# A change to a kernel

A Trainium2 kernel in raw Bass. Each change is traced through the code before it is run; then its result is given, and at the end why.

## The inputs

The reference program's inputs, by name, type and shape:

~~~text
x: float32 [4, 32, 32, 768]
L0_conv_Wqkv: float32 [768, 2304]
L0_conv_Wproj: float32 [768, 768]
L0_conv_bproj: float32 [768]
L0_conv_rel_pos_h: float32 [63, 64]
L0_conv_rel_pos_w: float32 [63, 64]
L1_conv_qkv_w: float32 [768, 2304]
L1_conv_qkv_b: float32 [2304]
L1_conv_proj_w: float32 [768, 768]
L1_conv_proj_b: float32 [768]
L1_conv_rel_pos_h: float32 [95, 64]
L1_conv_rel_pos_w: float32 [95, 64]
~~~

## The kernel

This version passes the check below. Parts that the changes do not touch are left out, as marked.

~~~python
from contextlib import ExitStack
import concourse.bass as bass
from concourse import mybir
F32 = mybir.dt.float32
F32R = mybir.dt.float32r
ALU = mybir.AluOpType
ACT = mybir.ActivationFunctionType
AX_X = mybir.AxisListType.X
P = 128
LAYERS, B, HW, C = 2, 4, 32, 768
S = HW * HW
HEADS, HD = 12, 64
PAIRS = HEADS // 2
CT = C // P
TT = S // P
GROUPS = 32
HALF = 512
WC = 256
QKV_CHUNKS, PROJ_CHUNKS = 3 * C // WC, C // WC
CHUNKS = QKV_CHUNKS + PROJ_CHUNKS
OFFS = 2 * HW - 1
SCALE = HD ** -0.5
EPS = 1e-5
STEPS = 8
AHEAD = 2
ORDER = ["SSV2V", "SSV3V", "SS4VV", "S5SVV", "6SSVV7", "SSVRV", "VVSS0", "SSVV1"]
TAKES = [[2], [3], [4], [5, 6], [7], [], [0], [1]]
RECIPS = 2 * 16 * (PAIRS - 1) + 16
V_PLACE = (0, 1, 2, 3, 0, 3)
ROW_AT = 5
def two_layers(nc, x, wqkv, wproj, qk_bias, v_bias, proj_bias, rel, code, ident, member, member_t,
               state):
    with ExitStack() as ctx:
        def sb(name, shape, dt=F32):
            return ctx.enter_context(nc.sbuf_tensor(name, shape, dt))
        def sem(name):
            return ctx.enter_context(nc.semaphore(name))
        sums_dram = nc.dram_tensor("sums_scratch", (LAYERS * B, HEADS, S), F32, kind="Internal").ap()
        recips_dram = nc.dram_tensor("recips_scratch", (LAYERS * B, HEADS, S), F32, kind="Internal").ap()
        qa = [sb("q_even", [P, CT, S]), sb("q_odd", [P, CT, S])]
        xT = qa[0]
        attn = qa[0]
        k32 = sb("k32", [P, CT, S])
        recip = k32
        v32 = sb("v32", [P, TT, C])
        resid = v32
        qT = v32[:, :, :].rearrange("p t c -> p (t c)").rearrange("p (m s) -> p m s", m=CT)
        wraw = sb("wraw", [P, 2, CT, WC])
        p32 = sb("p32", [P, 2, S])
        xin = qa[1][:, :, :].rearrange("p m s -> p (m s)").rearrange("p (t c) -> p t c", t=TT)
        sumrow = sb("sumrow", [P, S])
        codes = sb("codes", [P, S])
        idt = sb("idt", [P, P])
        tab = sb("tab", [P, 2, OFFS])
        qkb = sb("qkb", [P, 2 * CT])
        rowb = sb("rowb", [P, C])
# ... lines 57 to 68 left out
        k32_flat = k32[:, :, :].rearrange("p m s -> p (m s)")
        by_row = k32_flat[:, 0:HW * 96].rearrange("p (a n) -> p a n", n=96)
        by_col = [k32_flat[:, HW * 96:].rearrange("p (a n) -> p a n", n=P),
                  sumrow[:, :].rearrange("p (a n) -> p a n", n=P)]
        def windows(e, kind, first, count):
            base = tab[own[e], kind, first:first + 1]
            return bass.AP(tensor=base.tensor, offset=base.offset, ap=[list(base.ap[0]), [1, count], [1, HW]])
        R = sb("R", [P, 18 * S], F32R)
        def rtile(i):
            return R[:, i * S:(i + 1) * S]
# ... lines 79 to 84 left out
        def wsplit(slot, low):
            o = (0 if slot else 15 * S) + low * CT * WC
            return R[:, o:o + CT * WC].rearrange("p (k n) -> p k n", k=CT)
        own = [slice(0, HD), slice(HD, P)]
        other = [slice(HD, P), slice(0, HD)]
        first_other = [HD, 0]
        ps = ctx.enter_context(nc.psum_tensor("ps", [P, 8, HALF], F32))
        def D(i):
            return ps[:, 2 * i:2 * i + 2, :].rearrange("p a n -> p (a n)")
        consts = sem("consts")
        small = sem("small")
# ... lines 96 to 115 left out
        ws_ready = sem("ws_ready")
        mt_done = sem("mt_done")
        mt_act = sem("mt_act")
        mt_dve = sem("mt_dve")
        rel_done = sem("rel_done")
        rel_act = sem("rel_act")
        rel_dve = sem("rel_dve")
        v_done = sem("v_done")
        v_evac = sem("v_evac")
# ... lines 125 to 139 left out
        lo_ready = sem("lo_ready")
        pv_done = sem("pv_done")
        out_taken = sem("out_taken")
        sum_taken = sem("sum_taken")
        sum_stored = [sem("sum_stored0"), sem("sum_stored1")]
        rs_loaded = sem("rs_loaded")
        rs_ready = sem("rs_ready")
        rs_stored = sem("rs_stored")
        recip_loaded = sem("recip_loaded")
        an_ready = sem("an_ready")
        ah_ready = sem("ah_ready")
        al_pool = sem("al_pool")
        al_dve = sem("al_dve")
        v_dead = sem("v_dead")
        y_dead = sem("y_dead")
        xb_ready = sem("xb_ready")
        y_done = sem("y_done")
        y_evac = sem("y_evac")
        stored = sem("stored")
        block = ctx.enter_context(nc.Block())
        def rel_out(op, ps, dst, r, base, on_act):
            at = 2 * (r % (HW // 2))
            by_row = r < HW // 2
            q = base + (0 if by_row else HW)
            grid = dst[q:q + HW, :, :].rearrange("p m (h w) -> p m h w", h=HW)
            if by_row:
                out = grid[:, :, at:at + 2, :].rearrange("p m a w -> p a m w")
            else:
                out = grid[:, :, :, at:at + 2].rearrange("p m h a -> p a m h")
            in_ = ps[q:q + HW, r % 8, 0:2 * CT * HW].rearrange("p (a m w) -> p a m w", a=2, m=CT)
            return op(out, in_, ACT.Copy) if on_act else op(out, in_)
        @block.sync
        def _(sp):
            for dst, src in ((idt, ident), (codes, code), (memb, member), (membt, member_t)):
                sp.dma_start(dst[tuple([slice(None)] * len(dst.shape))], src).then_inc(consts, 16)
            sp.dma_start(xin, x[0].rearrange("(t p) c -> p t c", p=P)).then_inc(x_loaded, 16)
            def load_chunk(n, layer, j):
                sp.wait_ge(ws_ready, CHUNKS * n + j + 1)
                sp.sem_inc(gate, 1)
                w, c0 = (wqkv, j * WC) if j < QKV_CHUNKS else (wproj, (j - QKV_CHUNKS) * WC)
                src = w[bass.ds(layer, 1), :, c0:c0 + WC].rearrange("a (k p) n -> p (a k) n", p=P)
                sp.dma_start(wraw[:, j % 2, :, :], src).then_inc(w_loaded[j % 2], 16)
            load_chunk(0, 0, 0)
            load_chunk(0, 0, 1)
            sp.dma_start(state[0:B], x).then_inc(copied, 16)
            with sp.Fori(0, LAYERS * B) as lb:
                layer = lb // B
                sp.dma_start(tab[:, :, :], rel[bass.ds(layer, 1)].rearrange("a p r n -> p (a r) n")).then_inc(small, 16)
                sp.dma_start(qkb[:, :], qk_bias[bass.ds(layer, 1)].rearrange("a p m -> p (a m)")).then_inc(small, 16)
                sp.dma_start(rowb[:, :], v_bias[bass.ds(layer, 1)].to_broadcast([P, C])).then_inc(rowb_loaded, 16)
                for j in range(2, QKV_CHUNKS):
                    load_chunk(lb, layer, j)
                sp.wait_ge(v_evac, CT * (lb + 1))
                sp.sem_inc(gate, 1)
                sp.dma_start(rowb[:, :], proj_bias[bass.ds(layer, 1)].to_broadcast([P, C])).then_inc(rowb_loaded, 16)
                load_chunk(lb, layer, QKV_CHUNKS)
                load_chunk(lb, layer, QKV_CHUNKS + 1)
                with sp.Fori(0, PAIRS - 1) as p:
                    for e in range(2):
# ... lines 199 to 201 left out
                        sp.dma_start(sums_dram[bass.ds(lb, 1), bass.ds(2 * p + e, 1), :].rearrange("a h s -> (a h) s"),
                                     sumrow[r:r + 1, :]).then_inc(sum_stored[e], 16)
                    for e in range(2):
                        sp.wait_ge(sum_stored[e], 16 * ((PAIRS - e) * lb + p) + 32)
                        sp.sem_inc(gate, 1)
                    sp.dma_start(rs[:, :], sums_dram[bass.ds(lb, 1), bass.ds(2 * p, 2)].rearrange("a h s -> (a h s)").rearrange("(p n) -> p n", p=P)).then_inc(rs_loaded, 16)
# ... lines 208 to 217 left out
                sp.sem_inc(gate, 1)
                sp.dma_start(sums_dram[bass.ds(lb, 1), h], sumrow[HD:HD + 1, :]).then_inc(sum_stored[0], 16)
                sp.wait_ge(sum_stored[0], 16 * PAIRS * (lb + 1) + 16)
                sp.sem_inc(gate, 1)
                sp.dma_start(rs[:, 0:S // P], sums_dram[bass.ds(lb, 1), h].rearrange("a s -> (a s)").rearrange("(p n) -> p n", p=P)).then_inc(rs_loaded, 16)
# ... lines 223 to 238 left out
        def _(pe):
            def three(out, a, b, first, last):
                pe.matmul(out, a[0], b[0], start=first, stop=False)
                pe.matmul(out, a[0], b[1], start=False, stop=False)
                return pe.matmul(out, a[1], b[0], start=False, stop=last)
            def transposed_weights_tile(slot, m, dst, image):
                cols = slice(m * P, (m + 1) * P)
                for half in range(2):
                    toks = slice(half * HALF, (half + 1) * HALF)
                    for k in range(CT):
                        if image is not None and half == 0:
                            pe.wait_ge(xs_ready, CT * image + k + 1)
                        last = three(dst[:, toks], (wsplit(slot, 0)[:, k, cols], wsplit(slot, 1)[:, k, cols]),
                                     (xh[k][:, toks], xl[k][:, toks]), k == 0, k == CT - 1)
                return last
            def token_group(slot, half, k, dst):
                for i in range(4):
                    toks = slice((4 * half + i) * P, (4 * half + i + 1) * P)
                    last = three(dst[:, i * WC:(i + 1) * WC], (xh[k][:, toks], xl[k][:, toks]),
                                 (wsplit(slot, 0)[:, k, :], wsplit(slot, 1)[:, k, :]),
                                 k == 0 and i % 2 == 0, k == CT - 1 and i % 2 == 1)
                return last
            def max_tile(e, n, j, first=False):
                if j == 0:
                    pe.wait_ge(qh_ready, n + 1)
                    pe.wait_ge(kh_ready, n + 1)
                    if not first:
                        pe.wait_ge(row_ready, n)
                elif not first:
                    pe.wait_ge(max_taken, STEPS * n + j)
                elif j >= 2:
                    pe.wait_ge(max_taken, STEPS * n + j - 1)
                dst = D(1) if first and j % 2 else D(2)
                for half in range(2):
                    ks = slice(half * HALF, (half + 1) * HALF)
                    last = pe.matmul(dst[:, ks], Qh[e][:, j * P:(j + 1) * P], Kh[e][:, ks], start=True, stop=True)
                last.then_inc(max_done, 1)
            def max_row(e, n):
                pe.wait_ge(max_taken, STEPS * (n + 1))
                pe.matmul(ps[0:TT, 4, 0:P], nmax[:, e, :], idt[:, :], start=True, stop=True).then_inc(row_done, 1)
            def scores(e, n, u, s, i, guarded=True):
                if i == 0 and u == 0:
                    pe.wait_ge(low_ready, 2 * (n + 1))
                    pe.wait_ge(q3_ready, n + 1)
                    pe.wait_ge(row_ready, n + 1)
                if i == 0 and guarded:
                    pe.wait_ge(probs_ready, 2 * s - 2)
                qs = slice(u // 4 * HALF, (u // 4 + 1) * HALF)
                kt = 2 * (u % 4) + i
                ks = slice(kt * P, (kt + 1) * P)
                out = D(u % 2)[:, i * HALF:(i + 1) * HALF]
                pe.matmul(out, K3[e][:, ks], Q3[e][:, qs], start=True, stop=False)
                pe.matmul(out, Kh[e][:, ks], Ql[e][:, qs], start=False, stop=False)
                last = pe.matmul(out, Kh[e][:, ks], Qh[e][:, qs], start=False, stop=True)
                if i == 1:
                    last.then_inc(sc_done, 1)
            def values(e, n, u, s, i):
                half = u // 4
                if i == 0:
# ... lines 298 to 302 left out
                    pe.wait_ge(lo_ready, s + 3)
                out = ps[:, 6 + half, :]
                kt = 2 * (u % 4) + i
                cols = slice(i * HALF, (i + 1) * HALF)
                pe.matmul(out, V1[e][:, kt, :], Pl[u % 2][:, cols], start=(u % 4 == 0 and i == 0), stop=False)
                pe.matmul(out, V0[e][:, kt, :], Ph[u % 2][:, cols], start=False, stop=False)
                last = pe.matmul(out, V1[e][:, kt, :], Ph[u % 2][:, cols], start=False, stop=(u % 4 == 3 and i == 1))
                if i == 1:
                    last.then_inc(pv_done, 1)
            def pair(g, last_pair):
                for t in range(2 * STEPS):
                    e, u = t // STEPS, t % STEPS
                    n, s = 2 * g + e, 2 * STEPS * g + t
                    ahead = 2 if u > ROW_AT else 1
                    parts = {"S": 0, "V": 0}
                    for what in ORDER[u]:
                        if what == "V":
                            values(e, n, u, s, parts["V"])
                        elif what == "S":
                            if not (last_pair and t + AHEAD >= 2 * STEPS):
                                scores((t + AHEAD) // STEPS % 2, 2 * g + (t + AHEAD) // STEPS, (t + AHEAD) % STEPS,
                                       s + AHEAD, parts["S"])
                        elif last_pair and e + ahead > 1:
                            continue
                        elif what == "R":
                            max_row(1 - e, n + 1)
                        else:
                            max_tile((e + ahead) % 2, n + ahead, int(what))
                        if what in parts:
                            parts[what] += 1
            def transposes(n, c, after_attention=True):
                if c == 0:
                    pe.wait_ge(x_loaded, 16 * (n + 1))
                if c == 1 and after_attention:
                    pe.wait_ge(out_taken, 2 * HEADS * n + 2)
                    pe.wait_ge(sum_taken, 2 * HEADS * n + 2)
                if c >= 2:
                    pe.wait_ge(xt_ready, CT * n + c - 1)
                for t in range(TT):
                    last = pe.transpose(D(2 + c % 2)[:, t * P:(t + 1) * P], xin[:, t, c * P:(c + 1) * P], idt[:, :])
                last.then_inc(tr_done, 1)
            def group_sums(n, value):
                if value == 0:
                    pe.wait_ge(xt_ready, CT * (n + 1))
                    pe.wait_ge(aggr_ready, CT * (n + 1))
                else:
                    pe.wait_ge(norm_dve, 7 * n + 5)
                for c in range(CT):
                    moving = cvar[:, c:c + 1] if value else mv[:, c, 0:1]
                    last = pe.matmul(ps[0:GROUPS, 4 + 2 * value, 0:1], memb[:, c, :], moving, start=(c == 0), stop=(c == CT - 1))
                last.then_inc(norm_pe, 1)
            def group_spread(n, value):
                if value == 0:
                    pe.wait_ge(norm_dve, 7 * n + 1)
                else:
                    pe.wait_ge(norm_pool, n + 1)
                for c in range(CT):
                    last = pe.matmul(ps[:, 5 + 2 * value, c:c + 1], membt[:, c, :], gstat[:, 2 * value:2 * value + 1], start=True, stop=True)
                last.then_inc(norm_pe, 1)
            pe.wait_ge(consts, 64)
            for c in range(CT):
                transposes(0, c, after_attention=False)
            for value in range(2):
                group_sums(0, value)
                group_spread(0, value)
            with pe.Fori(0, LAYERS * B) as lb:
                def qk_tile(m):
                    if m % 2 == 0:
                        pe.wait_ge(ws_ready, CHUNKS * lb + m // 2 + 3)
                    last = transposed_weights_tile(m // 2 % 2, m % 2, D(m % 4), lb if m == 0 else None)
                    last.then_inc(mt_done, 1)
                for m in range(CT):
                    if m < 2:
                        pe.wait_ge(y_evac, CT * lb + m + 1)
                    if m >= 4:
                        pe.wait_ge(mt_act, CT * lb + m - 3)
                        pe.wait_ge(mt_dve, 3 * CT * lb + 2 * (m - 3))
                    qk_tile(m)
                pe.wait_ge(mt_act, CT * (lb + 1))
                pe.wait_ge(mt_dve, 3 * CT * lb + 2 * CT)
                pe.wait_ge(tab_ready, 6 * (lb + 1))
                grid = qT.rearrange("p m (h w) -> p m h w", h=HW)
                for r in range(HW):
                    if r >= 8:
                        pe.wait_ge(rel_act, HW * lb + r - 7)
                        pe.wait_ge(rel_dve, HW * lb + r - 7)
                    for i in range(2):
                        at = 2 * (r % (HW // 2)) + i
                        back = HW - 1 - at
                        if r < HW // 2:
                            moving, table = grid[:, :, at, :], by_row[:, back, :]
                        else:
                            moving, table = grid[:, :, :, at], by_col[back // 24][:, back % 24, :]
                        M = table.shape[-1]
                        last = pe.matmul(ps[0:M, r % 8, i * CT * HW:(i + 1) * CT * HW].rearrange("p (m w) -> p m w", m=CT),
                                         table, moving, start=True, stop=True)
                    last.then_inc(rel_done, 1)
                pe.wait_ge(rel_act, HW * (lb + 1))
                pe.wait_ge(rel_dve, HW * (lb + 1))
                for m in range(CT, 2 * CT):
                    if m >= CT + 4:
                        pe.wait_ge(mt_dve, 3 * CT * lb + 2 * CT + m - CT - 3)
                    qk_tile(m)
                n0 = HEADS * lb
                pe.wait_ge(mt_dve, 3 * CT * (lb + 1))
                for j in range(CT, QKV_CHUNKS):
                    pe.wait_ge(ws_ready, CHUNKS * lb + j + 3)
                    for half in range(2):
                        d = 2 * (j - CT) + half
                        if d >= 4:
                            pe.wait_ge(v_evac, CT * lb + (1 if d == 4 else 4))
                        for k in range(CT):
                            last = token_group(j % 2, half, k, D(V_PLACE[d]))
                            if d == 5:
                                last.then_inc(v_dead, 1)
                            if d == 4 and k < 4:
                                if k == 0:
                                    pe.wait_ge(v_evac, CT * lb + 3)
                                max_tile(0, n0, 2 * k, first=True)
                                max_tile(0, n0, 2 * k + 1, first=True)
                            if d == 5 and k == 1:
                                max_row(0, n0)
                        if d < 5:
                            last.then_inc(v_done, 1)
                pe.wait_ge(fill_dve, 4 * lb + 2)
                for u in range(AHEAD):
                    for i in range(2):
                        scores(0, n0, u, None, i, guarded=False)
                for j in range(2):
                    max_tile(1, n0 + 1, j)
                pe.wait_ge(v_evac, CT * (lb + 1))
                pe.sem_inc(gate, 1)
                with pe.Fori(0, PAIRS - 1) as p:
                    pair(PAIRS * lb + p, False)
                pair(PAIRS * lb + PAIRS - 1, True)
                pe.wait_ge(probs_ready, 4 * STEPS * PAIRS * (lb + 1))
                n = lb + 1
                between = {(0, 1): lambda: transposes(n, 0), (0, 5): lambda: transposes(n, 1),
                           (1, 1): lambda: transposes(n, 2), (1, 3): lambda: transposes(n, 3),
                           (1, 5): lambda: transposes(n, 4), (2, 1): lambda: transposes(n, 5),
                           (2, 4): lambda: group_sums(n, 0), (3, 0): lambda: group_spread(n, 0),
                           (3, 2): lambda: group_sums(n, 1), (3, 5): lambda: group_spread(n, 1)}
                for d in range(CT):
                    j, half = QKV_CHUNKS + d // 2, d % 2
                    if half == 0:
                        pe.wait_ge(ws_ready, CHUNKS * lb + j + 3)
                    if d >= 2:
                        pe.wait_ge(y_evac, CT * lb + d + 1)
                    for k in range(CT):
                        if d == 0 and k == 0:
                            pe.wait_ge(al_pool, 2 * (lb + 1))
                        if d == 0 and k >= 2:
                            pe.wait_ge(al_dve, 5 * lb + k - 1)
                        if d == 1 and k == CT - 1:
                            pe.wait_ge(al_dve, 5 * (lb + 1))
                        last = token_group(j % 2, half, k, D(half))
                        if d == CT - 1:
# ... lines 460 to 465 left out
        def _(act):
            def copy(out, in_):
                return act.activation(out, in_, ACT.Copy)
            def w_high(n, j):
                act.wait_ge(w_loaded[j % 2], 16 * (CHUNKS // 2 * n + j // 2 + 1))
                copy(wsplit(j % 2, 0), wraw[:, j % 2, :, :]).then_inc(wh_ready, 1)
            def x_out(n, c):
                act.wait_ge(tr_done, CT * n + c + 1)
                copy(xT[:, c, :], D(2 + c % 2)).then_inc(xt_ready, 1)
            def key_high(e, pr):
                copy(Kh[e][own[e], :], k32[own[e], bass.ds(pr, 1), :].rearrange("p a s -> p (a s)")).then_inc(kh_ready, 1)
            def query_copy(e, pr):
                copy(Q3[e][own[e], :], qa[e][own[e], bass.ds(pr, 1), :].rearrange("p a s -> p (a s)")).then_inc(q3_ready, 1)
            def split_v(e, pr):
                copy(V1[e][:, :, own[e]], v32[:, :, bass.ds(pr * P + e * HD, HD)]).then_inc(v1_ready, 1)
            def exps(u, s):
                act.wait_ge(sc_done, s + 1)
                act.wait_ge(lo_ready, s + 1)
                act.activation(p32[:, u % 2, :], D(u % 2), ACT.Exp).then_inc(probs_ready, 1)
                act.wait_ge(pv_done, s + 1)
                act.activation(Ph[u % 2], D(u % 2), ACT.Exp).then_inc(probs_ready, 1)
            def out_half(e, pr, s, half):
                act.wait_ge(pv_done, s + 3)
                copy(attn[own[e], bass.ds(pr, 1), half * HALF:(half + 1) * HALF].rearrange("p a s -> p (a s)"),
                     ps[own[e], 6 + half, :]).then_inc(out_taken, 1)
            def attn_high(c, toks=slice(None)):
                copy(xh[c][:, toks], attn[:, c, toks]).then_inc(ah_ready, 1)
            def x_high(n, k):
                act.wait_ge(xn_ready, CT * n + k + 1)
                copy(xh[k], xT[:, k, :]).then_inc(xh_ready, 1)
            def pair(lb, p, last_pair):
                g = PAIRS * lb + p
                for t in range(2 * STEPS):
                    e, u = t // STEPS, t % STEPS
                    n, s = 2 * g + e, 2 * STEPS * g + t
                    if not (last_pair and t + AHEAD >= 2 * STEPS):
                        exps((t + AHEAD) % STEPS, s + AHEAD)
                    if u % 4 == 3 and not (last_pair and e == 1):
                        out_half(e, p, s, u // 4)
                    if u == 1 and not (last_pair and e == 1):
                        act.wait_ge(pv_done, STEPS * n + 2)
                        split_v(1 - e, p + e)
                    if u == ROW_AT and not last_pair:
                        act.wait_ge(sc_done, STEPS * (n + 1))
                        key_high(e, p + 1)
                    if u == 2 and not (last_pair and e == 1):
                        act.wait_ge(sc_done, STEPS * n)
                        query_copy(1 - e, p + e)
                    if last_pair and t == 3:
                        act.wait_ge(q3_ready, HEADS * (lb + 1))
                        act.wait_ge(low_ready, 2 * HEADS * (lb + 1))
                        act.wait_ge(copied, 16)
                        act.dma_start(xin, state[bass.ds(lb + 1, 1)].rearrange("a (t p) c -> p (a t) c", p=P)).then_inc(x_loaded, 16)
                        act.wait_ge(v0_ready, HEADS * (lb + 1))
                        act.dma_start(resid[:, :, :], state[bass.ds(lb, 1)].rearrange("a (t p) c -> p (a t) c", p=P)).then_inc(resid_loaded, 16)
                    if last_pair and t == 7:
                        act.wait_ge(sc_done, STEPS * (n + 1))
                        act.wait_ge(an_ready, PAIRS * lb + 4)
                        attn_high(0)
                        w_high(lb, QKV_CHUNKS)
                    if last_pair and t == 9:
                        act.wait_ge(pv_done, STEPS * n + 2)
                        attn_high(1)
                    if last_pair and t in (14, 15):
                        act.wait_ge(sc_done, STEPS * (n + 1))
                        if t == 15:
                            act.wait_ge(an_ready, PAIRS * lb + 5)
                        attn_high(t - 12)
            for c in range(CT):
                x_out(0, c)
            w_high(0, 0)
            for k in range(CT):
                x_high(0, k)
            with act.Fori(0, LAYERS * B) as lb:
                act.wait_ge(y_dead, CT * lb + 1)
                w_high(lb, 1)
                act.wait_ge(small, 32 * (lb + 1))
                act.wait_ge(tab_zero, 2 * (lb + 1))
                for e, at_row, at_col in ((0, 64, 96), (1, 0, 32)):
                    for dst, at, first in ((by_row, at_row, 0), (by_col[0], at_col, 0), (by_col[1], at_col, 24)):
                        kind, count = int(dst is not by_row), dst.shape[1]
                        copy(dst[own[e], :, at:at + HW], windows(e, kind, first, count)).then_inc(tab_ready, 1)
                for m in range(CT):
                    act.wait_ge(mt_done, 2 * CT * lb + m + 1)
                    if m == 0:
                        act.wait_ge(stored, 16 * lb + 16)
                    act.activation(qT[:, m, :], D(m % 4), ACT.Identity, bias=qkb[:, m:m + 1]).then_inc(mt_act, 1)
                    if m % 2:
                        w_high(lb, m // 2 + 2)
                for r in range(HW):
                    act.wait_ge(rel_done, HW * lb + r + 1)
                    rel_out(act.activation, ps, qa[1], r, 0, True).then_inc(rel_act, 1)
                for m in range(CT + 1, 2 * CT, 2):
                    act.wait_ge(mt_done, 2 * CT * lb + m + 1)
# ... lines 560 to 573 left out
                with act.Fori(0, PAIRS - 1) as p:
                    pair(lb, p, False)
                pair(lb, PAIRS - 1, True)
                attn_high(4)
                act.wait_ge(pv_done, 2 * STEPS * PAIRS * (lb + 1) + 2)
                act.wait_ge(an_ready, PAIRS * (lb + 1))
                act.wait_ge(out_taken, 2 * HEADS * (lb + 1) + 1)
                attn_high(5, slice(0, HALF))
                w_high(lb, QKV_CHUNKS + 1)
                act.wait_ge(out_taken, 2 * HEADS * (lb + 1) + 2)
                attn_high(5, slice(HALF, S))
                act.wait_ge(al_pool, 2 * (lb + 1))
                x_out(lb + 1, 0)
# ... lines 587 to 598 left out
        def _(dve):
            for ring, free in ((ws_ready, 2), (lo_ready, 2), (pv_done, 2), (out_taken, 2), (sum_taken, 2),
                               (y_dead, 1), (y_evac, 2), (stored, 16), (sum_stored[0], 16), (sum_stored[1], 16)):
                dve.sem_inc(ring, free)
            def max_take(e, n, j, first=False):
                dve.wait_ge(max_done, STEPS * n + j + 1)
                dve.tensor_reduce(nmax[:, e, j:j + 1], D(1) if first and j % 2 else D(2), AX_X, ALU.max, negate=True).then_inc(max_taken, 1)
            def low(u, s):
                dve.wait_ge(probs_ready, 2 * (s + 1))
                dve.wait_ge(pv_done, s + 1)
                dve.tensor_tensor(Pl[u % 2], p32[:, u % 2, :], Ph[u % 2], ALU.subtract).then_inc(lo_ready, 1)
            def query_high(e, pr):
                dve.tensor_copy(Qh[e], qa[e][:, bass.ds(pr, 1), :].rearrange("p a s -> p (a s)")).then_inc(qh_ready, 1)
            def row(e, n):
                dve.wait_ge(row_done, n + 1)
                r = first_other[e]
                dve.tensor_tensor(Q3[e][r:r + TT, :].rearrange("p (t q) -> p t q", t=TT),
                                  ps[0:TT, 4:5, 0:P].to_broadcast([TT, TT, P]),
                                  codes[0:TT, :].rearrange("p (t q) -> p t q", t=TT), ALU.mult).then_inc(row_ready, 1)
            def sum_half(e, g, s, half):
                dve.wait_ge(pv_done, s + 3)
                if half == 0:
                    dve.wait_ge(sum_stored[e], 16 * g + 16)
                r = first_other[e]
                dve.tensor_copy(sumrow[r:r + 1, half * HALF:(half + 1) * HALF], ps[r:r + 1, 6 + half, :]).then_inc(sum_taken, 1)
            def invert_row(lb, a, b, last=False):
                e = 1
                half = a // HALF
                inverse = dve.reciprocal(sumrow[own[e], a:b], ps[other[e], 6 + half, a - half * HALF:b - half * HALF])
                if last:
                    inverse.then_inc(sum_taken, 1)
            def norm_half(lb, half):
                e = 1
                cols = slice(half * HALF, (half + 1) * HALF)
                dve.wait_ge(sum_taken, 2 * HEADS * (lb + 1) + half + 1)
                dve.tensor_tensor(attn[own[e], PAIRS - 1, cols], ps[own[e], 6 + half, :], sumrow[own[e], cols],
                                  ALU.mult).then_inc(out_taken, 1)
            def attn_low(lb, c, count, toks=slice(None)):
                dve.wait_ge(ah_ready, 7 * lb + count)
                dve.tensor_tensor(xl[c][:, toks], attn[:, c, toks], xh[c][:, toks], ALU.subtract).then_inc(al_dve, 1)
            def recips(lb, count, cols):
                dve.wait_ge(rs_loaded, 16 * (PAIRS * lb + count))
                dve.reciprocal(rs[:, cols], rs[:, cols]).then_inc(rs_ready, 1)
            def pair(lb, p, last_pair, first_pair=False):
                g = PAIRS * lb + p
                for t in range(2 * STEPS):
                    e, u = t // STEPS, t % STEPS
                    n, s = 2 * g + e, 2 * STEPS * g + t
                    if u == ROW_AT and e == 0 and first_pair:
                        dve.wait_ge(fill_done, 4 * lb + 1)
                    if u == ROW_AT and not (last_pair and e == 1):
                        row(1 - e, n + 1)
                    if u == ROW_AT and not last_pair:
                        dve.wait_ge(sc_done, STEPS * (n + 1))
                        query_high(e, p + 1)
                    ahead = 2 if u > ROW_AT else 1
                    if not (last_pair and e + ahead > 1):
                        for j in TAKES[u]:
                            max_take((e + ahead) % 2, n + ahead, j)
                    if last_pair and t in (12, 13):
                        if t == 12:
                            dve.wait_ge(pv_done, s + 2)
                            dve.wait_ge(sum_stored[0], 16 * PAIRS * (lb + 1) + 16)
                        for i in range(2):
                            a = (2 * (t - 12) + i) * HALF // 4
                            invert_row(lb, a, a + HALF // 4, last=a + HALF // 4 == HALF)
                    if u == 6 and not (last_pair and e == 1):
                        sum_half(e, (PAIRS - e) * lb + p, s - 3, 0)
                    if not (last_pair and t + AHEAD >= 2 * STEPS):
                        low((t + AHEAD) % STEPS, s + AHEAD)
                    if u == 7 and not (last_pair and e == 1):
                        sum_half(e, (PAIRS - e) * lb + p, s, 1)
                    if t == 4 and not first_pair:
                        recips(lb, p, slice(None))
                    if last_pair and t == 11:
                        recips(lb, PAIRS, slice(0, S // P))
                    if last_pair and t == 14:
                        norm_half(lb, 0)
                    if last_pair and t == 15:
                        attn_low(lb, 2, 3)
            def x_stats(n, c):
                dve.wait_ge(xt_ready, CT * n + c + 1)
                for half in range(2):
                    dve.bn_stats(stats[:, c, 6 * half:6 * half + 6], xT[:, c, half * HALF:(half + 1) * HALF]).then_inc(stat_ready, 1)
            def x_aggregate(n):
                dve.wait_ge(stat_ready, 2 * CT * (n + 1))
                dve.sem_inc(gate, 1)
                for c in range(CT):
                    dve.bn_aggr(mv[:, c, :], stats[:, c, :]).then_inc(aggr_ready, 1)
            def means_in(n):
                dve.wait_ge(norm_pe, 4 * n + 1)
                dve.tensor_copy(gstat[:, 0:1], ps[0:GROUPS, 4, 0:1]).then_inc(norm_dve, 1)
            def deviations(n):
                dve.wait_ge(norm_pe, 4 * n + 2)
                dve.tensor_copy(cmean[:, :], ps[:, 5, 0:CT]).then_inc(norm_dve, 1)
                dve.wait_ge(norm_dve, 7 * n + 2)
                dve.tensor_tensor(dev[:, :], mv[:, :, 0], cmean[:, :], ALU.subtract).then_inc(norm_dve, 1)
                dve.wait_ge(norm_dve, 7 * n + 3)
                dve.tensor_tensor(dev2[:, :], dev[:, :], dev[:, :], ALU.mult).then_inc(norm_dve, 1)
                dve.wait_ge(norm_dve, 7 * n + 4)
                dve.tensor_tensor(cvar[:, :], dev2[:, :], mv[:, :, 1], ALU.add).then_inc(norm_dve, 1)
            def variances_in(n):
                dve.wait_ge(norm_pe, 4 * n + 3)
                dve.tensor_scalar(gstat[:, 1:2], ps[0:GROUPS, 6, 0:1], EPS, None, ALU.add).then_inc(norm_dve, 1)
            def normalise(n):
                dve.wait_ge(norm_pe, 4 * n + 4)
                dve.tensor_copy(crstd[:, :], ps[:, 7, 0:CT]).then_inc(norm_dve, 1)
                dve.wait_ge(norm_dve, 7 * (n + 1))
                for c in range(CT):
                    dve.tensor_scalar(xT[:, c, :], xT[:, c, :], cmean[:, c:c + 1], crstd[:, c:c + 1],
                                      ALU.subtract, ALU.mult).then_inc(xn_ready, 1)
            def x_low(n, k):
                dve.wait_ge(xh_ready, CT * n + k + 1)
                dve.tensor_tensor(xl[k], xT[:, k, :], xh[k], ALU.subtract).then_inc(xs_ready, 1)
            def y_out(lb, d):
                if d < CT - 1:
                    dve.wait_ge(y_done, (CT - 1) * lb + d + 1)
                else:
                    dve.wait_ge(y_dead, CT * (lb + 1) + 1)
                t0, cols = d % 2 * 4, slice(d // 2 * WC, (d // 2 + 1) * WC)
                out = resid[:, t0:t0 + 4, cols]
                dve.tensor_tensor(out, D(d % 2).rearrange("p (t n) -> p t n", t=4), out, ALU.add).then_inc(y_evac, 1)
# ... lines 721 to 729 left out
            with dve.Fori(0, LAYERS * B) as lb:
                dve.wait_ge(small, 32 * (lb + 1))
                for m in range(CT):
                    dve.wait_ge(mt_act, CT * lb + m + 1)
                    if m == 0:
                        dve.wait_ge(xs_ready, CT * (lb + 1))
                    for e in range(2):
                        dve.tensor_scalar(qa[e][own[e], m, :], D(m % 4)[own[e], :], qkb[own[e], m:m + 1], None,
                                          ALU.add).then_inc(mt_dve, 1)
                for r in range(HW):
                    dve.wait_ge(rel_done, HW * lb + r + 1)
                    rel_out(dve.tensor_copy, ps, qa[0], r, HD, False).then_inc(rel_dve, 1)
                for m in range(CT):
                    dve.wait_ge(mt_done, 2 * CT * lb + CT + m + 1)
                    dve.tensor_scalar(k32[:, m, :], D((CT + m) % 4), qkb[:, CT + m:CT + m + 1], SCALE,
                                      ALU.add, ALU.mult).then_inc(mt_dve, 1)
                dve.wait_ge(rowb_loaded, 32 * lb + 16)
                def v_out(d):
                    if d < CT - 1:
                        dve.wait_ge(v_done, (CT - 1) * lb + d + 1)
                    else:
                        dve.wait_ge(v_dead, CT * (lb + 1))
                    t0, cols = d % 2 * 4, slice(d // 2 * WC, (d // 2 + 1) * WC)
                    bias = rowb[:, cols].rearrange("p (a n) -> p a n", a=1).to_broadcast([P, 4, WC])
                    dve.tensor_tensor(v32[:, t0:t0 + 4, cols], D(V_PLACE[d]).rearrange("p (t n) -> p t n", t=4), bias,
                                      ALU.add).then_inc(v_evac, 1)
# ... lines 756 to 759 left out
                v_out(3)
                n0 = HEADS * lb
                for j in range(TT):
                    max_take(0, n0, j, first=True)
                v_out(4)
                def fill(tile, value):
                    dve.memset(tile.bitcast(F32), value).then_inc(fill_dve, 1)
                dve.wait_ge(v_dead, CT * lb + 1)
                fill(Q3[0][other[0], :], 0.0)
                dve.wait_ge(fill_dve, 4 * lb + 1)
                row(0, n0)
                fill(K3[0][other[0], :], 1.0)
                dve.wait_ge(v_dead, CT * lb + 2)
# ... lines 773 to 777 left out
                v_out(5)
                max_take(1, n0 + 1, 0)
                low(0, 2 * STEPS * PAIRS * lb)
                max_take(1, n0 + 1, 1)
                low(1, 2 * STEPS * PAIRS * lb + 1)
                pair(lb, 0, False, first_pair=True)
                with dve.Fori(0, PAIRS - 2) as i:
                    pair(lb, i + 1, False)
                pair(lb, PAIRS - 1, True)
                attn_low(lb, 3, 4)
                dve.wait_ge(pv_done, 2 * STEPS * PAIRS * (lb + 1) + 2)
                attn_low(lb, 4, 5)
                attn_low(lb, 5, 6, slice(0, HALF))
                invert_row(lb, HALF, S, last=True)
                norm_half(lb, 1)
                n = lb + 1
                attn_low(lb, 5, 7, slice(HALF, S))
                x_stats(n, 0)
                dve.wait_ge(xb_ready, TT // 2 * (2 * lb + 1))
# ... lines 797 to 815 left out
        def _(pool):
            pool.memset(gstat[:, 3:4], -0.5).then_inc(primed, 1)
            pool.wait_ge(primed, 1)
            def w_low(lb, j):
                pool.wait_ge(wh_ready, CHUNKS * lb + j + 1)
                pool.tensor_tensor(wsplit(j % 2, 1), wraw[:, j % 2, :, :], wsplit(j % 2, 0), ALU.subtract).then_inc(ws_ready, 1)
            def split_qk(e, pr, n, v_tiles=None):
                pool.wait_ge(qh_ready, n + 1)
                pool.tensor_tensor(Ql[e], qa[e][:, bass.ds(pr, 1), :].rearrange("p a s -> p (a s)"), Qh[e],
                                   ALU.subtract).then_inc(low_ready, 1)
                pool.wait_ge(kh_ready, n + 1)
                if v_tiles is not None:
                    pool.wait_ge(v_dead, v_tiles)
                pool.wait_ge(low_ready, 2 * n + 1)
                pool.tensor_tensor(K3[e][own[e], :], k32[own[e], bass.ds(pr, 1), :].rearrange("p a s -> p (a s)"),
                                   Kh[e][own[e], :], ALU.subtract).then_inc(low_ready, 1)
                pool.wait_ge(low_ready, 2 * (n + 1))
                pool.sem_inc(gate, 1)
            def split_v(e, pr, n):
                pool.wait_ge(v1_ready, n + 1)
                pool.tensor_tensor(V0[e][:, :, own[e]], v32[:, :, bass.ds(pr * P + e * HD, HD)], V1[e][:, :, own[e]],
                                   ALU.subtract).then_inc(v0_ready, 1)
            def inverse_deviation(n):
                pool.wait_ge(norm_dve, 7 * n + 6)
                pool.tensor_tensor(gstat[:, 2:3], gstat[:, 1:2], gstat[:, 3:4], ALU.pow).then_inc(norm_pool, 1)
                pool.wait_ge(norm_pool, n + 1)
                pool.sem_inc(gate, 1)
            def fill(tile, value):
                pool.memset(tile.bitcast(F32), value).then_inc(fill_done, 1)
            def normalise(lb, p):
                pool.wait_ge(recip_loaded, RECIPS * lb + 32 * (p + 1))
                pool.wait_ge(out_taken, 2 * HEADS * lb + 4 * (p + 1) + 2)
                tile = attn[:, bass.ds(p, 1), :].rearrange("p a s -> p (a s)")
                pool.tensor_tensor(tile, tile, recip[:, bass.ds(p, 1), :].rearrange("p a s -> p (a s)"), ALU.mult).then_inc(an_ready, 1)
            def attn_low(lb, c):
                pool.wait_ge(ah_ready, 7 * lb + c + 1)
                pool.tensor_tensor(xl[c], attn[:, c, :], xh[c], ALU.subtract).then_inc(al_pool, 1)
            def splits(lb, p, previous):
                for e in range(2):
                    n = HEADS * lb + 2 * p + e
                    split_v(1 - e, p + e, n + 1)
                    split_qk(e, p + 1, n + 2)
                    if previous is not None and e == 0:
                        normalise(lb, previous)
            w_low(0, 0)
            inverse_deviation(0)
            with pool.Fori(0, LAYERS * B) as lb:
# ... lines 863 to 866 left out
                for j in range(1, QKV_CHUNKS):
                    w_low(lb, j)
                n0 = HEADS * lb
                split_qk(0, 0, n0, CT * lb + 1)
                split_v(0, 0, n0)
                pool.wait_ge(v_dead, CT * (lb + 1))
                pool.sem_inc(gate, 1)
                fill(Q3[1][other[1], :], 0.0)
                fill(K3[1][other[1], :], 1.0)
                split_qk(1, 0, n0 + 1)
                fill(V1[1][:, :, other[1]], 1.0)
                fill(V0[1][:, :, other[1]], 0.0)
# ... lines 879 to 898 left out
def kernel(x, L0_conv_Wqkv, L0_conv_Wproj, L0_conv_bproj, L0_conv_rel_pos_h, L0_conv_rel_pos_w,
# ... lines 900 to 903 left out
    def f(a):
        return np.asarray(a)
# ... lines 906 to 931 left out
    ins = [nc.dram_tensor(f"in_{k}", a.shape, mybir.dt.from_np(a.dtype), kind="ExternalInput").ap() for k, a in arrays.items()]
    out = nc.dram_tensor("state", ((LAYERS + 1) * B, S, C), F32, kind="ExternalOutput").ap()
# ... lines 934 to 937 left out
~~~

## The check

Each version is built for the chip and then run in the instruction-level simulator with its race detector on. The run must end, and the outputs must be finite and agree with the reference within bounds. A version can fail by a data race, a semaphore race, a deadlock, NaN or inf, wrong values, a read of memory that it has not written, or a refusal by the build. The simulator fills memory that was never written with NaN and refuses most reads of bytes that still belong to an earlier tile.

## Change 1, to the kernel above

~~~diff
--- before.py
+++ after.py
@@ -26,6 +26,7 @@
 ORDER = ["SSV2V", "SSV3V", "SS4VV", "S5SVV", "6SSVV7", "SSVRV", "VVSS0", "SSVV1"]
 TAKES = [[2], [3], [4], [5, 6], [7], [], [0], [1]]
 RECIPS = 2 * 16 * (PAIRS - 1) + 16
+REL_BANKS = (0, 1, 2, 3, 6, 7)
 V_PLACE = (0, 1, 2, 3, 0, 3)
 ROW_AT = 5
 def two_layers(nc, x, wqkv, wproj, qk_bias, v_bias, proj_bias, rel, code, ident, member, member_t,
@@ -166,7 +167,7 @@
                 out = grid[:, :, at:at + 2, :].rearrange("p m a w -> p a m w")
             else:
                 out = grid[:, :, :, at:at + 2].rearrange("p m h a -> p a m h")
-            in_ = ps[q:q + HW, r % 8, 0:2 * CT * HW].rearrange("p (a m w) -> p a m w", a=2, m=CT)
+            in_ = ps[q:q + HW, REL_BANKS[r % len(REL_BANKS)], 0:2 * CT * HW].rearrange("p (a m w) -> p a m w", a=2, m=CT)
             return op(out, in_, ACT.Copy) if on_act else op(out, in_)
         @block.sync
         def _(sp):
@@ -378,14 +379,15 @@
                         pe.wait_ge(mt_act, CT * lb + m - 3)
                         pe.wait_ge(mt_dve, 3 * CT * lb + 2 * (m - 3))
                     qk_tile(m)
+                qk_tile(CT)
                 pe.wait_ge(mt_act, CT * (lb + 1))
                 pe.wait_ge(mt_dve, 3 * CT * lb + 2 * CT)
                 pe.wait_ge(tab_ready, 6 * (lb + 1))
                 grid = qT.rearrange("p m (h w) -> p m h w", h=HW)
                 for r in range(HW):
-                    if r >= 8:
-                        pe.wait_ge(rel_act, HW * lb + r - 7)
-                        pe.wait_ge(rel_dve, HW * lb + r - 7)
+                    if r >= len(REL_BANKS):
+                        pe.wait_ge(rel_act, HW * lb + r - len(REL_BANKS) + 1)
+                        pe.wait_ge(rel_dve, HW * lb + r - len(REL_BANKS) + 1)
                     for i in range(2):
                         at = 2 * (r % (HW // 2)) + i
                         back = HW - 1 - at
@@ -394,32 +396,33 @@
                         else:
                             moving, table = grid[:, :, :, at], by_col[back // 24][:, back % 24, :]
                         M = table.shape[-1]
-                        last = pe.matmul(ps[0:M, r % 8, i * CT * HW:(i + 1) * CT * HW].rearrange("p (m w) -> p m w", m=CT),
+                        last = pe.matmul(ps[0:M, REL_BANKS[r % len(REL_BANKS)], i * CT * HW:(i + 1) * CT * HW].rearrange("p (m w) -> p m w", m=CT),
                                          table, moving, start=True, stop=True)
                     last.then_inc(rel_done, 1)
                 pe.wait_ge(rel_act, HW * (lb + 1))
                 pe.wait_ge(rel_dve, HW * (lb + 1))
-                for m in range(CT, 2 * CT):
+                for m in range(CT + 1, 2 * CT):
                     if m >= CT + 4:
                         pe.wait_ge(mt_dve, 3 * CT * lb + 2 * CT + m - CT - 3)
                     qk_tile(m)
                 n0 = HEADS * lb
-                pe.wait_ge(mt_dve, 3 * CT * (lb + 1))
                 for j in range(CT, QKV_CHUNKS):
                     pe.wait_ge(ws_ready, CHUNKS * lb + j + 3)
                     for half in range(2):
                         d = 2 * (j - CT) + half
-                        if d >= 4:
+                        if d < 4:
+                            pe.wait_ge(mt_dve, 3 * CT * lb + 3 * CT - 3 + d)
+                        else:
                             pe.wait_ge(v_evac, CT * lb + (1 if d == 4 else 4))
                         for k in range(CT):
                             last = token_group(j % 2, half, k, D(V_PLACE[d]))
                             if d == 5:
                                 last.then_inc(v_dead, 1)
-                            if d == 4 and k < 4:
-                                if k == 0:
+                            if d == 4 and 1 <= k <= 4:
+                                if k == 1:
                                     pe.wait_ge(v_evac, CT * lb + 3)
-                                max_tile(0, n0, 2 * k, first=True)
-                                max_tile(0, n0, 2 * k + 1, first=True)
+                                max_tile(0, n0, 2 * k - 2, first=True)
+                                max_tile(0, n0, 2 * k - 1, first=True)
                             if d == 5 and k == 1:
                                 max_row(0, n0)
                         if d < 5:
@@ -428,8 +431,8 @@
                 for u in range(AHEAD):
                     for i in range(2):
                         scores(0, n0, u, None, i, guarded=False)
-                for j in range(2):
-                    max_tile(1, n0 + 1, j)
+                        if u == 1:
+                            max_tile(1, n0 + 1, i)
                 pe.wait_ge(v_evac, CT * (lb + 1))
                 pe.sem_inc(gate, 1)
                 with pe.Fori(0, PAIRS - 1) as p:
@@ -522,6 +525,7 @@
                         act.wait_ge(sc_done, STEPS * (n + 1))
                         act.wait_ge(an_ready, PAIRS * lb + 4)
                         attn_high(0)
+                    if last_pair and t == 10:
                         w_high(lb, QKV_CHUNKS)
                     if last_pair and t == 9:
                         act.wait_ge(pv_done, STEPS * n + 2)
~~~

### Trace

1. The diff, hunk by hunk.
   - New constant `REL_BANKS = (0, 1, 2, 3, 6, 7)`: six PSUM banks, without 4 and 5.
   - `rel_out` reads bank `REL_BANKS[r % 6]` instead of `r % 8`.
   - PE: `qk_tile(CT)` is issued before the `mt_act`/`mt_dve` waits. It writes D(2), banks 4 and 5, and reads wsplit slot 1 and xh/xl.
   - PE rel loop: the ring wait uses depth 6 and the matmul output uses `REL_BANKS`.
   - PE K loop starts at CT+1. The full `mt_dve` wait is removed, and each of d=0..3 waits for `3*CT-3+d`.
   - PE d=4: the first-head max tiles move from k=0..3 to k=1..4.
   - PE: max tiles of head n0+1 are interleaved with the scores of u=1.
   - ACT: `w_high(lb, QKV_CHUNKS)` moves from t=7 to t=10.

2. Rel ring. The wait is `rel_act >= HW*lb + r - 5` for r>=6. At r=6 the bank is 0, and the wait for 1 covers r=0. At r=17 the bank is index 5, bank 7, and the wait for 12 covers r=11. At r=31 the index is 1, and the wait for 26 covers r=25. The matmul and both `rel_out` calls use the same index. Banks 4 and 5 stay untouched, so the tile left in D(2) survives the loop.

3. Does DVE read the early tile correctly? For m=6, DVE waits `mt_done >= 12*lb + 7` and reads `D((CT+0) % 4)` = D(2), after its rel loop. It then writes k32, where by_row and by_col[0] live. By then DVE has waited for every `rel_done`, so the PE has finished those table reads. This holds.

4. Weights for `qk_tile(CT)`: m//2 = 3, slot 1, wait `ws_ready >= 12*lb + 6`. The semaphore starts at 2, so this means chunks 0..3 are split. ACT issues `w_high(lb, 3)` in its loop at m=3 (`m // 2 + 2`), which needs only mt_done for m=3 and the load of chunk 3. No cycle arises.

5. D(2) before that tile: who used it last? It was q tile m=2, written to D(2) and read by ACT (`act.activation(qT[:, m, :], D(m % 4), ...)`, count 3 of `mt_act`). DVE also read it twice, at counts 5 and 6 of `mt_dve`. PE waits so far in trip lb=0: m=4 takes mt_act>=1, mt_dve>=2, and m=5 takes mt_act>=2, mt_dve>=4. The rule that follows D(2) would be mt_act>=3, mt_dve>=6. `qk_tile(CT)` now comes straight after m=5, while `mt_act >= 6` and `mt_dve >= 12` come after it.

6. Does another wait supply the missing order? For ACT it does: `ws_ready >= 6` comes from Pool `w_low(lb, 3)`, which waits `wh_ready >= 4`. ACT's `w_high(lb, 3)` stands behind activations m=2 and m=3 on ACT, whose queue the Trainium skill's PSUM page describes as strict FIFO.

7. For DVE the same chain is followed backwards. `w_low(3)` waits on `wh_ready` only. `w_high(3)` waits on `w_loaded[1]`, and that load waits on `ws_ready >= 4`, chunk 1. ACT's m=3 waits on `mt_done`, and PE m=3 has no DVE wait for q tiles. Nothing takes `mt_dve` beyond 4. DVE's own wait before reading m=2 is `mt_act >= 3`, which orders its start and not its end. `image` is None for m=6, so no xs_ready wait applies either; that semaphore would only show DVE work before the q loop anyway. The left-out lines do not fall inside the PE sequence, ACT's q loop or `w_low`. The start=True write to banks 4 and 5 is thus unordered with DVE's two reads of m=2: head halves 0..63 and 64..127 of D(2), counts 5 and 6.

8. Is the gap merely nominal? In time, PE runs m=4 and m=5 (36 matmuls each) after DVE's count 2, so DVE usually finishes in time. An ordering check looks for the semaphore edge, which is absent. The skill's PSUM page also says a TensorE write and a VectorE read of one bank and quadrant at once raise a collision, and asks for a semaphore guard by bank.

9. K loop remainder. m=7 writes D(3) after the full rel waits, m=8 D(0), m=9 D(1). m=10 writes D(2) after `mt_dve >= 13`, which is tile m=6. m=11 waits for 14, tile m=7. These are ordered.

10. V groups. d=0 in D(0) waits for 15, K tile m=8; d=1 for 16, m=9; d=2 for 17, m=10; d=3 for 18, m=11. Each wait matches its buffer's last reader.

11. Max tiles at d=4. k=1..4 give j = 0,1 up to 6,7. The `v_evac >= 3` wait now stands at k=1 and covers d=1 in D(1) and d=2 in D(2). The group itself accumulates in D(0), banks 0 and 1, so interleaving leaves its accumulation alone. `max_row` at d=5, k=1 waits `max_taken >= 8`, later than all eight tiles.

12. Interleaved scores of u=1. They write D(1), the max tiles D(2). Tile j=1 waits for `max_taken` of j=0, which DVE takes before `low(0)`; that take needs no sc_done of u=1. The producers of head n0+1's qh/kh are partly left out, so that part cannot be fully closed, though the printed `split_qk(1, 0, n0 + 1)` shows no need for sc_done 2.

13. `w_high(lb, QKV_CHUNKS)` at t=10 writes slot 1 later than before, with ACT's earlier waits (sc_done at t=7, pv_done at t=9) still ahead of it. ACT's steps 8 to 10 need PE and DVE progress, not chunk 9. No loop is seen; Pool's order near there is left out.

14. Weighing. The outstanding fault is the PE write of `qk_tile(CT)` into D(2) without `mt_dve >= 18*lb + 6`. It exists in every trip and appears early in the first one. The other hunks carry matching counts. Numbers would probably come out right, so the forecast is a reported data race on PSUM banks 4 and 5.

Verdict before the run: it fails with a data race (chance of passing: 12 in 100).

### Result

The version failed with a data race.

~~~text
PsumBankConflict: PSUM bank conflict (core 0): PE WRITE(ps) and the earlier DVE READ(ps) both use PSUM bank 4, partitions 0-31, and nothing orders them: the earlier instruction is DVE instruction #42 and engine PE is only synchronized with DVE instructions through #41.
Prior Instruction I-3887 : DVE TensorScalarPtr wait:S[mt_act]>=R[DVE_tmp_3884] out=[dt.float32@q_even_set+2048:[[6144, 64], [1, 1024]]] in=[dt.float32@ps_set+2048:[[4096, 64], [1, 1024]], dt.float32@qkb_set+2:[[12, 64], [1, 1]]] op0=AluOpType.add reverse0=False op1=AluOpType.bypass reverse1=False apply_transpose=False is_tensor_scalar_addr=False is_scalar_tensor_tensor=False is_tensor_tensor_scan=False negate_second_output=False  update:S[mt_dve]++1
Current Instruction I-691 :  PE Matmult wait:S[ws_ready]>=R[PE_tmp_688] out=[dt.float32@ps_set+2048:[[4096, 128], [1, 512]]] in=[dt.float32r@R_set+3072:[[18432, 128], [1, 512]], dt.float32r@R_set:[[18432, 128], [1, 128]]] start_tensor_calc=True stop_tensor_calc=False tile_size=(128, 128) tile_position=(0, 0) 
~~~

## Trying a fix

Steps 5 to 7 found this fault. The message's DVE instruction #42 writes q_even at 2048 from ps at 2048, so it is tile m=2, e=0, the fifth `mt_dve` count. PE's `Matmult`, waiting on `ws_ready`, is the added `qk_tile(CT)`, synchronized only through #41. It needs `mt_dve` six counts into the trip.

~~~diff
--- before.py
+++ after.py
@@ -380,4 +380,5 @@
                         pe.wait_ge(mt_dve, 3 * CT * lb + 2 * (m - 3))
                     qk_tile(m)
+                pe.wait_ge(mt_dve, 3 * CT * lb + 6)
                 qk_tile(CT)
                 pe.wait_ge(mt_act, CT * (lb + 1))
~~~

The wait covers both DVE reads of D(2), and DVE's own `mt_act` wait puts ACT's read before them. Those reads need only q tiles PE has already issued, so no cycle arises. The K, V and rel counts agree with their buffers. The remaining risk is the max tile placed between the u=1 scores: if the left-out ACT lines delay `kh_ready` behind the second `sc_done`, it would deadlock, though that seems unlikely. Chance of passing: 83 in 100.

The patched version passed the check.

The pass, in the simulator and not on a chip, confirms the missing order and the cure; the deadlock named as a risk, a guess at left-out lines, did not appear. "need only q tiles PE has already issued" is too narrow: ACT's m=2 also stands behind `stored` and `w_high(lb, 2)`. The early tile stays before the full waits, giving up only its overlap with DVE's reads of m=2. The other hunks were not tested alone.

## Why change 1 failed

The rule is in the message and in the Trainium skill's PSUM page: accesses by two engines to one bank and quadrant must be ordered. There the hardware does not arbitrate, so an overlap raises a collision and can give wrong data. Before the change, the full `mt_dve` wait ahead of the rel loop stood before this tile. Whether the two overlap in time on a chip was not run.

The trace in hindsight. Steps 5 to 7 decided it, and they hold. Step 8's claim that DVE "usually finishes in time" and step 14's that numbers "would probably come out right" are guesses, not run. Step 4's "needs only" is too narrow in the same way as the try's sentence: ACT's queue also puts its earlier waits, `stored` among them, ahead of that `w_high`; that no cycle arises stands. Steps 12 and 13 leaned partly on left-out lines; the patched version keeps both of those changes, so the simulator accepts them. Step 7 closed the `ws_ready` route on printed lines, except that lines 863 to 866, ahead of `w_low` in Pool's loop, are left out; the message agrees with it.

To carry over. When an instruction that touches PSUM is hoisted above a wait, find the earlier accesses by other engines to the same bank and quadrant, reads and writes alike, and check that the waits still ahead of it, directly or through a chain, cover each engine's last one. Count every increment: here DVE reads one tile twice and adds two.
